# A change to a kernel

A Trainium2 kernel in raw Bass. Each change is traced through the code before it is run; then its result is given, and at the end why.

## The inputs

The reference program's inputs, by name, type and shape:

~~~text
L0_attn_x: float32 [4, 1024, 256]
L0_attn_W_DQ: float32 [256, 64]
L0_attn_W_UQ: float32 [64, 256]
L0_attn_W_QR: float32 [64, 128]
L0_attn_W_DKV: float32 [256, 64]
L0_attn_W_UK: float32 [64, 256]
L0_attn_W_UV: float32 [64, 256]
L0_attn_W_KR: float32 [256, 8]
L0_attn_W_O: float32 [256, 256]
L0_ffn_Wg: float32 [256, 8]
L0_ffn_W1: float32 [8, 256, 512]
L0_ffn_b1: float32 [8, 512]
L0_ffn_W2: float32 [8, 512, 256]
L0_ffn_b2: float32 [8, 256]
~~~

## The kernel

This version passes the check below. Parts that the changes do not touch are left out, as marked.

~~~python
from contextlib import ExitStack
import concourse.bass as bass
import numpy as np
from concourse import mybir
ALU = mybir.AluOpType
ACT = mybir.ActivationFunctionType
AX = mybir.AxisListType
F32 = mybir.dt.float32
F32R = mybir.dt.float32r
I32 = mybir.dt.int32
U32 = mybir.dt.uint32
P = 128
B, S, D = 4, 1024, 256
HEADS, DH, DR, LAT = 16, 16, 8, 64
QUAD = 32
GROUPS = HEADS // 4
TILES = S // P
CHUNK = 512
CHUNKS = S // CHUNK
DT = D // P
FIRST_CONSTS = 3
CONSTS = 11
DVE_MAIN_STEPS, DVE_LATE_STEPS = 8, 48
WEIGHT_LOADS = 2 * 8 + 2
STACK_DMAS = 8
E, TOPK, HID = 8, 2, 512
FT = HID // P
EPS = 1e-5
SCALE = float(DH + DR) ** -0.5
CLIP = 80.0
EXP_LO = float(np.exp(-CLIP * SCALE))
EXP_HI = float(np.exp(CLIP * SCALE))
TOKENS = B * S
REGION = TOKENS + P
SPARE = E * REGION
MOE_TILES = (TOKENS * TOPK + E * (P - 1)) // P + 1
assert MOE_TILES % 2 == 0
ROW = D + 2
DUMMY = 2 * P
UNITS = [(g, c, kt, hp) for g in range(GROUPS) for c in range(CHUNKS)
         for kt in range(4 * c + 4) for hp in range(2)]
NU = len(UNITS)
PER_G = NU // GROUPS
C0 = 8
LAG = 6
S_SLOTS, P_SLOTS = 3, LAG + 2
POOL_BEHIND = 1
def offset_in_chunk(c, kt):
    return max(0, kt - 4 * c) * P
def is_diag(u):
    _, c, kt, _ = UNITS[u]
    return kt >= 4 * c
def behind(b, u, k, before):
    if u >= k:
        return b, u - k
    return (b - 1, NU + u - k) if before else None
MASKS_BEFORE = [sum(is_diag(v) for v in range(u)) for u in range(NU + 1)]
N_MASK = MASKS_BEFORE[NU]
MISC = {}
def place(kind, group, positions, first=0):
    for n, i in enumerate(positions):
        assert group * PER_G + i not in MISC
        MISC[group * PER_G + i] = (kind, n + first)
PLAN = dict(proj=[1, 3, 8, 9], ot=[6, 16], at=[10, 12, 17, 20], wo=[11, 14, 19, 22], x1t=[10, 12, 14, 17], lg=[11, 13, 15, 18], x_t=[19, 20, 21, 22], rk=[11], c_t=[14, 18], kr=[19, 20, 21, 22], v=[10, 11, 12, 13])
RSTD_AT, NORM_AT, ROUTE_AT, EXP_AT, GATES_AT, POS_AT, SCATTER_AT = 24, 24, 43, 47, 51, 59, 62
for _g in range(GROUPS):
    place("proj", _g, PLAN["proj"])
    place("ot", _g, PLAN["ot"][0:1], (2 * _g + 7) % 8)
    place("ot", _g, PLAN["ot"][1:2], 2 * _g)
for _k, _g in (("at", 0), ("wo", 0), ("x1t", 1), ("lg", 1), ("x_t", 1), ("rk", 2), ("c_t", 2), ("kr", 2), ("v", 3)):
    place(_k, _g, PLAN[_k])
ACT_TAKES = ("x_t", "c_t", "v", "at", "x1t")
LATE = ("at", "wo", "x1t", "lg", "rk")
NEXT = ("x_t", "c_t", "kr", "v")
JOBS = {"proj": 16, "ot": 8, "at": 4, "wo": 4, "x1t": 4, "lg": 4, "rk": 1, "x_t": 4, "c_t": 2,
        "kr": 4, "v": 4}
PROLOGUE = ([("x_t", 0), ("x_t", 1), ("c_t", 0), ("kr", 0), ("proj", 0), ("kr", 1), ("x_t", 2), ("x_t", 3),
             ("proj", 1), ("c_t", 1), ("kr", 2), ("proj", 2), ("kr", 3), ("proj", 3)]
            + [("v", n) for n in range(4)])
EPILOGUE = [("at", 0), ("at", 1), ("wo", 0), ("wo", 1), ("ot", 7), ("at", 2), ("at", 3), ("wo", 2), ("wo", 3),
            ("x1t", 0), ("x1t", 1), ("lg", 0), ("lg", 1), ("rk", 0),
            ("x1t", 2), ("x1t", 3), ("lg", 2), ("lg", 3), ("rk", 1)]
def tiles_of(h):
    return range(TILES) if h is None else range(h * TILES // 2, (h + 1) * TILES // 2)
def span(h):
    tiles = tiles_of(h)
    return slice(tiles[0], tiles[-1] + 1)
def part(b, h, per_batch=1):
    if h is None:
        return (b + 1) * per_batch
    return b * per_batch + (h + 1) * max(per_batch // 2, 1)
class Tally:
    def __init__(self):
        self.n, self.reg, self.start, self.per, self.at = 0, None, 0, 0, 0
    def value(self):
        return self.n if self.reg is None else (self.reg - self.start) * self.per + self.n
    def next(self):
        self.n += 1
        return self.value()
    def enter(self, reg, start, per):
        self.reg, self.start, self.per, self.at = reg, start, per, self.n
    def leave(self, iterations):
        assert self.n - self.at == self.per, f"{self.n - self.at} steps in the loop"
        self.n, self.reg = self.at + iterations * self.per, None
def layer(nc, x, w_dq, w_uq, w_qr, w_dkv, w_uk, w_uv, w_kr, w_o, wg, w1, b1, w2, b2,
          c_ident, c_sel, c_rope, c_tri, c_iota, out, dbg=None):
    ctx = ExitStack()
    with ctx:
        def sem(name):
            return ctx.enter_context(nc.semaphore(name))
        psum_scope = ExitStack()
        def psum(name, shape, where=None):
            return (where or psum_scope).enter_context(nc.psum_tensor(name, shape, F32))
        x1_d = dbg[0] if dbg else nc.dram_tensor("x1_scratch", (TOKENS, D), F32).ap()
        xs_d = dbg[1] if dbg else nc.dram_tensor("expert_in_scratch", (SPARE + P, ROW), F32).ap()
        ys_d = nc.dram_tensor("expert_out_scratch", (DUMMY + TOPK * TOKENS, D), F32).ap()
        keep = ctx
        def sb(name, shape, dt=F32, where=None):
            return (where or keep).enter_context(nc.sbuf_tensor(name, shape, dt))
        ident = sb("ident", [P, P])
        iota = sb("iota", [P, MOE_TILES + 1])
# ... lines 122 to 131 left out
            x_t = sb("x_t", [P, DT, S], where=operands)
# ... lines 133 to 152 left out
        ready = {k: sem(f"{k}_in_psum") for k in JOBS}
        taken = {k: sem(f"{k}_taken") for k in JOBS}
# ... lines 155 to 164 left out
        s_w = sem("expert_weights_loaded")
        tails_ready, tables_ready = sem("tail_rows_ready"), sem("tile_tables_ready")
        tails_zero = sem("region_tails_zeroed")
        c_tab = sem("table_chain")
        c_main, c_late, c_pool = sem("dve_chain"), sem("dve_chain_late"), sem("pool_chain")
        attn_scope = ExitStack()
        A = attn_scope
        wdown = sb("wdown", [P, DT, P], where=A)
        wup = sb("wup", [P, GROUPS, 4, QUAD], where=A)
        wkr = sb("wkr", [P, DT, P], where=A)
        wuv = sb("wuv", [P, D], where=A)
        wo = sb("wo", [P, DT, D], where=A)
        wgate = sb("wgate", [P, DT, E], where=A)
        sel = sb("sel", [P, P], where=A)
        tri = sb("tri", [P, 2, P], where=A)
        rope = sb("rope", [P, S], where=A)
        x_in = sb("x_in", [P, 2, 2, D], where=A)
        c_t = sb("c_t", [P, S], where=A)
        kr_part = sb("kr_part", [P, CHUNK], where=A)
        kr = sb("kr", [P, S], where=A)
        full = sb("full", [P, 2, CHUNK], where=A)
        v_new = sb("v_new", [P, TILES, 4 * DH], where=A)
        v_aug = sb("v_aug", [P, TILES, HEADS, DH + 1], where=A)
        p_sb = sb("p_sb", [P, P_SLOTS, 2, CHUNK], where=A)
        o_t = sb("o_t", [P, 2, CHUNK], where=A)
        recip = sb("recip", [P, 4, 4], where=A)
        attn = sb("attn", [P, TILES, D], where=A)
        attn_t = sb("attn_t", [P, 2, DT, 2 * P], where=A)
        z = sb("z", [P, TILES, ROW], where=A)
        token = sb("token", [P, TILES, 1], where=A)
        scratch = attn[:].rearrange("p t d -> p (t d)")
        def piece(at, *shape):
            view = scratch[:, at:at + int(np.prod(shape))]
            return view if len(shape) == 1 else view.rearrange("p (a b) -> p a b", a=shape[0])
        NT = MOE_TILES
        EXPERT, READ = range(2)
# ... lines 201 to 210 left out
        lg = sb("lg", [P, TILES, E], where=A)
# ... lines 212 to 219 left out
        rk = sb("rk", [P, 2, TILES, E], where=A)
# ... lines 221 to 225 left out
        scores = psum("scores", [P, S_SLOTS, 2, CHUNK])
        acc = psum("acc", [P, CHUNK])
        misc = psum("misc", [P, CHUNK])
        def bank_for(kind, n, sequence):
            if sequence is None:
                return misc[:]
            i = sequence.index((kind, n)) % (2 * S_SLOTS)
            return scores[:, i // 2, i % 2, :]
# ... lines 234 to 236 left out
        with nc.Block() as block:
            @block.sync
            def _(sp):
                n = 0
                def const(dst, src):
                    nonlocal n
                    n += 1
                    sp.dma_start(dst, src).then_inc(s_first if n <= FIRST_CONSTS else s_const, 16)
                for m in range(2):
                    sp.dma_start(x_in[:, m], x_tiles[m]).then_inc(s_xin[m], 16)
                const(ident[:], c_ident)
                const(wdown[:, :, 0:LAT], w_dq.rearrange("(t p) n -> p t n", p=P))
                const(wdown[:, :, LAT:P], w_dkv.rearrange("(t p) n -> p t n", p=P))
                const(sel[:], c_sel)
                const(rope[:], c_rope)
                sp.wait_ge(s_zero, 2)
                const(wup[0:LAT, :, :, 0:DH].rearrange("p g j d -> p (g j) d"),
                      w_uq.rearrange("k (h d) -> k h d", d=DH))
                const(wup[0:LAT, :, :, DH:DH + DR].rearrange("p g j d -> p (g j) d"),
                      w_qr.rearrange("k (h d) -> k h d", d=DR))
                const(wup[LAT:P, :, :, 0:DH].rearrange("p g j d -> p (g j) d"),
                      w_uk.rearrange("k (h d) -> k h d", d=DH))
                const(wkr[:, :, DH:DH + DR], w_kr.rearrange("(t p) n -> p t n", p=P))
                const(wuv[LAT:P, :], w_uv)
                const(wo[:], w_o.rearrange("(t p) n -> p t n", p=P))
# ... lines 262 to 265 left out
                def x_in_load(b, m):
                    sp.wait_ge(ready["x_t"], b * 4 + m - 1)
                    sp.nop(nofuse=True)
                    sp.dma_start(x_in[:, m % 2], x_tiles[b * 4 + m]).then_inc(s_xin[m % 2], 16)
                def stack(b, g):
                    sp.wait_ge(s_lo, (b * GROUPS + g + 1) * 4)
                    sp.nop(nofuse=True)
                    if not (isinstance(b, int) and b * GROUPS + g < 2):
                        sp.wait_ge(s_qk, (b * GROUPS + g - 1) * PER_G)
                    for j in range(4):
                        for r in range(4):
                            q_part, k_part = r // 2, 2 + r % 2
                            sp.dma_start(stacks[QUAD * r:QUAD * (r + 1), g % 2, j].bitcast(F32),
                                         home[QUAD * j:QUAD * (j + 1), q_part:k_part + 1:k_part - q_part, :].bitcast(F32)
                                         ).then_inc(s_stack[j // 2], 16)
# ... lines 281 to 309 left out
                with sp.Fori(1, B - 1) as b:
                    body(b, True, True)
                body(B - 1, True, False)
                sp.wait_ge(s_x1st, 16 * (B - 1))
                sp.wait_ge(s_scat, 256 * (B - 1))
                sp.dma_start(z[:, :, 0:D], x_batch[B - 1]).then_inc(s_z, 16)
                sp.wait_ge(s_qk, (B - 1) * NU + 3 * PER_G)
                for e in range(E):
                    sp.dma_start(w1_sb[:, e], w1[e].rearrange("(t p) n -> p t n", p=P)).then_inc(s_w, 16)
                sp.wait_ge(ready["kr"], 4 * B)
                sp.dma_start(b2_sb[:], b2.partition_broadcast(P)).then_inc(s_w, 16)
                for i in range(2):
                    sp.wait_ge(s_stack[i], B * GROUPS * STACK_DMAS * 16)
                sp.dma_start(b1_sb[:], b1.partition_broadcast(P)).then_inc(s_w, 16)
                sp.wait_ge(s_qk, B * NU)
                for e in range(E):
                    sp.dma_start(w2_sb[:, e], w2[e].rearrange("(t p) n -> p t n", p=P)).then_inc(s_w, 16)
                sp.wait_ge(s_x1, 8 * B)
                sp.dma_start(x1_batch[B - 1], z[:, :, 0:D]).then_inc(s_x1st, 16)
# ... lines 329 to 338 left out
            def _(pe):
                last = {}
                def job(kind, n, b, sequence=None):
# ... lines 342 to 348 left out
                        for dt in range(DT):
                            for t in range(2):
                                mm = nc.tensor.transpose(misc[:, (dt * 2 + t) * P:(dt * 2 + t + 1) * P],
                                                         x_in[:, n % 2, t, dt * P:(dt + 1) * P], ident[:])
                    elif kind == "c_t":
                        pe.wait_ge(taken["x_t"], b * 4 + 2 * n + 2)
                        for dt in range(DT):
                            mm = nc.tensor.matmul(misc, wdown[:, dt, :], x_t[:, dt, n * CHUNK:(n + 1) * CHUNK],
                                                  start=dt == 0, stop=dt == DT - 1)
                    elif kind == "kr" and n % 2 == 0:
                        pe.wait_ge(taken["x_t"], b * 4 + n + 2)
                        c = n // 2
                        for dt in range(DT):
                            mm = nc.tensor.matmul(misc, wkr[:, dt, :], x_t[:, dt, c * CHUNK:(c + 1) * CHUNK],
                                                  start=dt == 0, stop=dt == DT - 1)
                    elif kind == "kr":
                        pe.wait_ge(taken["kr"], b * 4 + n)
                        mm = nc.tensor.matmul(misc, sel[:], kr_part[:], start=True, stop=True)
                    elif kind == "v":
                        pe.wait_ge(taken["c_t"], b * 2 + n // 2 + 1)
                        for t in range(2):
                            kt = 2 * n + t
                            mm = nc.tensor.matmul(misc[:, t * D:(t + 1) * D], c_t[LAT:P, kt * P:(kt + 1) * P],
                                                  wuv[LAT:P, :], start=True, stop=True)
                    elif kind == "proj":
                        g, c, is_k = n // 4, (n % 4) // 2, n % 2
                        pe.wait_ge(taken["c_t"], b * 2 + c + 1)
                        rows = slice(LAT, P) if is_k else slice(0, LAT)
                        mm = nc.tensor.matmul(misc, wup[rows, g].rearrange("p j d -> p (j d)"),
# ... lines 378 to 383 left out
                    elif kind == "at":
                        pe.wait_ge(taken["ot"], b * 8 + (7 if n < 2 else 8))
                        for dt in range(DT):
                            for t in range(2):
                                mm = nc.tensor.transpose(misc[:, (dt * 2 + t) * P:(dt * 2 + t + 1) * P],
                                                         attn[:, 2 * n + t, dt * P:(dt + 1) * P], ident[:])
                    elif kind == "wo":
                        pe.wait_ge(taken["at"], b * 4 + n + 1)
                        for t in range(2):
                            for dt in range(DT):
# ... lines 394 to 402 left out
                    elif kind == "lg":
                        pe.wait_ge(taken["x1t"], b * 4 + n + 1)
                        for t in range(2):
                            for dt in range(DT):
# ... lines 407 to 409 left out
                    elif kind == "rk":
# ... lines 411 to 413 left out
                        for a in range(2):
                            mm = nc.tensor.matmul(misc[:, a * tn * E:(a + 1) * tn * E], tri[:, a, :],
                                                  hots[:, span(h), :].rearrange("p t e -> p (t e)"),
                                                  start=True, stop=True)
                    mm.then_inc(ready[kind], 1)
                def qk(b, u):
                    g, c, kt, hp = UNITS[u]
# ... lines 421 to 425 left out
                    for a in range(2):
                        j = 2 * hp + a
                        mm = nc.tensor.matmul(scores[:, u % S_SLOTS, a, o:CHUNK],
                                              stacks[:, g % 2, j, 1, kt * P:(kt + 1) * P],
                                              stacks[:, g % 2, j, 0, c * CHUNK + o:(c + 1) * CHUNK],
                                              start=True, stop=True)
                    mm.then_inc(s_qk, 1)
                def pv(b, u):
                    g, c, kt, hp = UNITS[u]
# ... lines 435 to 445 left out
                    for j in range(4):
                        mm = nc.tensor.matmul(acc[QUAD * j:QUAD * j + DH + 1, o:CHUNK],
                                              v_aug[:, kt, 4 * g + j, :],
                                              p_sb[:, (u + j // 2) % P_SLOTS, j % 2, o:CHUNK],
                                              start=kt == 0, stop=kt == 4 * c + 3)
                    mm.then_inc(s_pv, 1)
                def body(b, late, nxt):
                    for u in range(NU):
# ... lines 454 to 477 left out
                for kind, n in PROLOGUE:
                    if (kind, n) == ("kr", 0):
                        pe.wait_ge(s_const, 16 * CONSTS)
                        pe.wait_ge(s_setup, 5)
                    job(kind, n, 0, PROLOGUE)
                for kind in ("proj", "v"):
                    pe.wait_ge(taken[kind], 4)
                last.clear()
                body(0, False, True)
# ... lines 487 to 498 left out
            def _(act):
                def exp(b, u):
                    _, c, kt, _ = UNITS[u]
                    o = offset_in_chunk(c, kt)
                    act.wait_ge(s_qk, b * NU + u + 1)
                    if not (isinstance(b, int) and b == 0 and u < P_SLOTS):
                        act.wait_ge(s_pv, b * (NU // 2) + (u - P_SLOTS) // 2 + 1)
                    nc.scalar.activation(p_sb[:, u % P_SLOTS, :, o:CHUNK], scores[:, u % S_SLOTS, :, o:CHUNK],
                                         ACT.Exp, scale=SCALE).then_inc(s_exp, 1)
                def evac(kind, n, b, sequence=None):
                    act.wait_ge(ready[kind], b * JOBS[kind] + n + 1)
                    misc = bank_for(kind, n, sequence)
                    m2 = misc.rearrange("p (a n) -> p a n", a=2)
                    if kind == "x_t":
                        if not (isinstance(b, int) and b == 0):
                            act.wait_ge(ready["kr"], b * 4)
                        to = x_t[:, :, n * 2 * P:(n + 1) * 2 * P]
                    elif kind == "c_t":
                        if not (isinstance(b, int) and b == 0):
                            act.wait_ge(ready["proj"], b * 16)
                            act.wait_ge(ready["v"], b * 4)
                        to, m2 = c_t[:, n * CHUNK:(n + 1) * CHUNK], misc
                    elif kind == "v":
                        if not (isinstance(b, int) and b == 0):
                            act.wait_ge(s_vcopy, b)
                            act.wait_ge(s_pv, (b - 1) * (NU // 2) + (GROUPS - 1) * PER_G // 2)
                        last_g = (GROUPS - 1) * 4
                        vh = m2.rearrange("p t (h d) -> p t h d", d=DH)
                        nc.scalar.copy(v_aug[:, 2 * n:2 * n + 2, 0:last_g, 0:DH], vh[:, :, 0:last_g, :])
                        to, m2 = v_new[:, 2 * n:2 * n + 2, :], m2[:, :, last_g * DH:]
                    elif kind == "at":
                        if n >= 2:
                            act.wait_ge(ready["wo"], b * 4 + n - 1)
                        else:
                            act.wait_ge(ready["ot"], b * 8 + 7)
                        to = attn_t[:, n % 2, :, :]
                    elif kind == "x1t":
                        if n >= 2:
                            act.wait_ge(ready["lg"], b * 4 + n - 1)
                        to = x1_t[:, n % 2, :, :]
                    nc.scalar.copy(to, m2).then_inc(taken[kind], 1)
                def acc_out(b, n):
                    units = PER_G * (n // 2) + (C0 if n % 2 == 0 else PER_G)
                    act.wait_ge(s_pv, (b * NU + units) // 2 if isinstance(b, int) else b * (NU // 2) + units // 2)
                    if not (isinstance(b, int) and b == 0 and n < 2):
                        act.wait_ge(ready["ot"], b * 8 + n - 1)
                    nc.scalar.copy(o_t[:, n % 2, :], acc[:]).then_inc(s_acc, 1)
                def router_exp(b, h=None):
                    act.wait_ge(s_dexp, part(b, h))
                    nc.scalar.activation(ex[:, span(h)].rearrange("p t e -> p (t e)"),
                                         dlt[:, span(h)].rearrange("p t e -> p (t e)"), ACT.Exp).then_inc(s_eexp, 1)
# ... lines 550 to 579 left out
                    if kind == "rk":
                        router_exp(B - 1, n)
            @block.vector
            def _(dve):
                main, late_t = Tally(), Tally()
                def evac(kind, n, b, sequence=None):
                    dve.wait_ge(ready[kind], b * JOBS[kind] + n + 1)
                    misc = bank_for(kind, n, sequence)
                    m2 = misc.rearrange("p (a n) -> p a n", a=2)
                    if kind == "kr" and n % 2 == 0:
                        c = n // 2
                        nc.vector.tensor_tensor(kr_part[:], misc, rope[:, c * CHUNK:(c + 1) * CHUNK],
                                                ALU.mult).then_inc(taken[kind], 1)
                    elif kind == "kr":
                        c = n // 2
                        nc.vector.tensor_copy(kr[:, c * CHUNK:(c + 1) * CHUNK], misc).then_inc(taken[kind], 1)
                    elif kind == "proj":
                        g, c, is_k = n // 4, (n % 4) // 2, n % 2
                        if not (isinstance(b, int) and b == 0 and n < 2):
                            dve.wait_ge(s_lo, b * 16 + n - 1)
                        cs = slice(c * CHUNK, (c + 1) * CHUNK)
                        if is_k:
                            dve.wait_ge(taken["kr"], b * 4 + 2 * c + 2)
                            nc.vector.tensor_tensor(full[:, 1, :], misc, kr[:, cs], ALU.add).then_inc(taken[kind], 1)
                        else:
                            nc.vector.tensor_tensor(full[:, 0, :], misc, rope[:, cs], ALU.mult).then_inc(taken[kind], 1)
                        if n % 4 == 0 and not (isinstance(b, int) and b * 4 + g == 0):
                            for i in range(2):
                                dve.wait_ge(s_stack[i], (b * GROUPS + g) * STACK_DMAS * 16)
                        dve.wait_ge(taken[kind], b * 16 + n + 1)
                        nc.vector.tensor_copy(home[:, 2 * is_k, cs], full[:, is_k, :]).then_inc(s_hi, 1)
                    elif kind == "ot":
                        g, c = n // 2, n % 2
                        m4 = misc.rearrange("p (i j r) -> p i j r", i=4, j=4)
                        if not (isinstance(b, int) and b == 0):
                            dve.wait_ge(ready["at"], (b - 1) * 4 + 2 * c + 2)
                        nc.vector.reciprocal(recip[:], m4[:, :, :, DH]).then_inc(c_main, 1)
                        dve.wait_ge(c_main, main.next())
                        nc.vector.tensor_tensor(
                            attn[:, 4 * c:4 * c + 4, g * 4 * DH:(g + 1) * 4 * DH].rearrange("p i (j d) -> p i j d", j=4),
                            m4[:, :, :, 0:DH], recip[:].unsqueeze(3).to_broadcast([P, 4, 4, DH]), ALU.mult
                        ).then_inc(taken[kind], 1)
                    elif kind == "wo":
                        dve.wait_ge(s_z, (b + 1) * 16)
                        zz = z[:, 2 * n:2 * n + 2, 0:D]
                        nc.vector.tensor_tensor(zz, m2, zz, ALU.add).then_inc(taken[kind], 1)
                        dve.wait_ge(taken[kind], b * 4 + n + 1)
                        for t in range(2 * n, 2 * n + 2):
                            nc.vector.bn_stats(stats[:, t, :], z[:, t, 0:D]).then_inc(c_late, 1)
# ... lines 629 to 633 left out
                    elif kind == "lg":
                        nc.vector.tensor_copy(lg[:, 2 * n:2 * n + 2, :],
                                              misc[:, 0:2 * E].rearrange("p (t e) -> p t e", t=2)
                                              ).then_inc(taken[kind], 1)
                    elif kind == "rk":
                        h = None if sequence is None else n
                        tn = len(tiles_of(h))
                        nc.vector.tensor_copy(rk[:, :, span(h)], misc[:, 0:2 * tn * E].rearrange(
                            "p (a t e) -> p a t e", a=2, t=tn)).then_inc(taken[kind], 1)
                def step(ins):
                    ins.then_inc(c_late, 1)
                    dve.wait_ge(c_late, late_t.next())
                def top_two(b, h=None):
                    ts, tiles = span(h), tiles_of(h)
                    sh = [P, len(tiles), E]
                    dve.wait_ge(taken["lg"], part(b, h, 4))
                    if not (isinstance(b, int) and b == 0):
                        dve.wait_ge(s_eexp, b)
                        dve.wait_ge(ready["rk"], b)
                    dve.nop(nofuse=True)
                    for t in tiles:
                        nc.vector.max(top[:, t, :], lg[:, t, :]).then_inc(c_late, 1)
                        v = late_t.next()
                    dve.wait_ge(c_late, v)
                    dve.nop(nofuse=True)
                    for t in tiles:
                        nc.vector.max_index(topi[:, t, :], top[:, t, :], lg[:, t, :]).then_inc(c_late, 1)
                        v = late_t.next()
                    nc.vector.tensor_tensor(dlt[:, ts], top[:, ts], top[:, ts, 0:1].to_broadcast(sh),
# ... lines 663 to 672 left out
                def gates_of(b, h=None):
                    ts = span(h)
                    dve.wait_ge(s_eexp, part(b, h))
                    step(nc.vector.tensor_reduce(den[:, ts].rearrange("p t o -> p (t o)"), ex[:, ts], AX.X, ALU.add))
                    step(nc.vector.reciprocal(den[:, ts], den[:, ts]))
                    step(nc.vector.tensor_tensor(gate_all[:, b, :, ts].rearrange("p k t -> p t k"), ex[:, ts, 0:TOPK],
                                                 den[:, ts].to_broadcast([P, len(tiles_of(h)), TOPK]), ALU.mult))
# ... lines 680 to 699 left out
                def norm(b, t, h=None):
                    if t == tiles_of(h)[0]:
                        dve.wait_ge(s_rstd, part(b, h))
                    nc.vector.tensor_scalar(z[:, t, 0:D], z[:, t, 0:D], mv[:, t, 0:1], rstd[:, t, :],
                                            ALU.subtract, ALU.mult).then_inc(s_x1, 1)
                def clip(b, u):
                    _, c, kt, _ = UNITS[u]
                    o = offset_in_chunk(c, kt)
                    dve.wait_ge(s_exp, b * NU + u + 1)
                    pp = p_sb[:, u % P_SLOTS, :, o:CHUNK]
                    nc.vector.tensor_scalar(pp, pp, EXP_LO, EXP_HI, ALU.max, ALU.min).then_inc(s_clip, 1)
                def v_place(b):
                    if not (isinstance(b, int) and b == 0):
                        dve.wait_ge(s_pv, b * (NU // 2))
                    dve.wait_ge(taken["v"], (b + 1) * 4)
                    nc.vector.tensor_copy(v_aug[:, :, (GROUPS - 1) * 4:, 0:DH],
                                          v_new[:].rearrange("p t (h d) -> p t h d", d=DH)).then_inc(s_vcopy, 1)
# ... lines 717 to 752 left out
                    def step(ins):
                        ins.then_inc(c_tab, 1)
                        dve.wait_ge(c_tab, steps.next())
# ... lines 756 to 834 left out
                def low_part(b, n):
                    c, is_k = (n % 4) // 2, n % 2
                    cs = slice(c * CHUNK, (c + 1) * CHUNK)
                    pool.wait_ge(s_hi, b * 16 + n + 1)
                    nc.gpsimd.tensor_tensor(home[:, 2 * is_k + 1, cs], full[:, is_k, :],
                                            home[:, 2 * is_k, cs].bitcast(F32), ALU.subtract).then_inc(s_lo, 1)
                def mask(b, u):
                    _, c, kt, _ = UNITS[u]
                    o = offset_in_chunk(c, kt)
                    pool.wait_ge(s_clip, b * NU + u + 1)
                    pool.nop(nofuse=True)
                    pp = p_sb[:, u % P_SLOTS, :, o:o + P]
                    nc.gpsimd.affine_select(out=pp, in_=pp, compare_op=ALU.is_ge, fill=0.0, base=0,
                                            pattern=[[0, 2], [1, P]], channel_multiplier=-1).then_inc(s_mask, 1)
                def rstd_of(b, h=None):
                    ts = span(h)
                    pool.wait_ge(s_stat, part(b, h, TILES))
                    pool.nop(nofuse=True)
                    nc.gpsimd.tensor_scalar(rstd[:, ts], mv[:, ts, 1:2], EPS, None, ALU.add).then_inc(c_pool, 1)
                    pool.wait_ge(c_pool, chain.next())
                    nc.gpsimd.tensor_tensor(rstd[:, ts], rstd[:, ts], expo[:, ts], ALU.pow).then_inc(s_rstd, 1)
                def scatter(b, n, h=None):
                    k, t = n % 2, n // 2
                    if t == tiles_of(h)[0] and k == 0:
                        pool.wait_ge(s_posr, part(b, h))
                        pool.wait_ge(s_x1, part(b, h, TILES))
                        pool.nop(nofuse=True)
                    nc.gpsimd.indirect_dma_start(
                        out=xs_d, out_offset=bass.IndirectOffsetOnAxis(ap=pos[:, k, t:t + 1], axis=0),
                        in_=z[:, t, :], in_offset=None).then_inc(s_scat, 16)
# ... lines 865 to 910 left out
        rows = sb("rows", [P, 2, TOPK, TILES, D])
        res = sb("res", [P, B, TILES, D])
        moe_scope = ExitStack()
        M = moe_scope
# ... lines 915 to 927 left out
        LOOP_END = MOE_TILES - 2
# ... lines 929 to 933 left out
                def load_rows(n, slot, first=False):
                    row = sp.value_load(table[0:1, READ, bass.ds(n, 1)], min_val=0, max_val=SPARE)
                    if not first:
                        sp.wait_ge(s_xsT_ps, n - 1)
                        sp.wait_ge(c_dest, 2 * n - 2)
                    sp.nop(nofuse=True)
                    sp.dma_start(xs[:, slot, :], xs_d[bass.ds(row, P), :]).then_inc(s_xs[slot], 16)
# ... lines 941 to 952 left out
                def rows_t(n, slot, first=False):
                    pe.wait_ge(s_xs[slot], 16 * (n // 2 + 1) if isinstance(n, int) else (n - slot) * 8 + 16)
                    if not first:
                        pe.wait_ge(s_xsT, n - 1)
                    for dt in range(DT):
                        mm = nc.tensor.transpose(ps_x[slot][:, dt * P:(dt + 1) * P],
                                                 xs[:, slot, dt * P:(dt + 1) * P], ident[:])
                    mm.then_inc(s_xsT_ps, 1)
                def up(n, slot, first=False):
                    e = pe.value_load(table[0:1, EXPERT, bass.ds(n, 1)], min_val=0, max_val=E - 1)
                    pe.wait_ge(s_xsT, n + 1)
                    if not first:
                        pe.wait_ge(s_h, n - 1)
                    for dt in range(DT):
                        mm = nc.tensor.matmul(ps_h[slot][:, :], xs_t[:, slot, dt, :], w1_sb[:, e, dt, :],
                                              start=dt == 0, stop=dt == DT - 1)
                    mm.then_inc(s_h_ps, 1)
                def hidden_t(n, slot, first=False):
                    pe.wait_ge(s_h, n + 1)
                    if not first:
                        pe.wait_ge(s_hT, n - 1)
                    for f in range(FT):
                        mm = nc.tensor.transpose(ps_t[slot][:, f * P:(f + 1) * P],
                                                 h[:, slot, f * P:(f + 1) * P], ident[:])
                    mm.then_inc(s_hT_ps, 1)
                def down(n, slot, first=False):
                    e = pe.value_load(table[0:1, EXPERT, bass.ds(n, 1)], min_val=0, max_val=E - 1)
                    pe.wait_ge(s_hT, n + 1)
                    if not first:
                        pe.wait_ge(s_y, n - 1)
                    for f in range(FT):
                        mm = nc.tensor.matmul(ps_y[slot][:, 0:D], h_t[:, slot, f, :], w2_sb[:, e, f, :],
                                              start=f == 0, stop=f == FT - 1)
                    mm.then_inc(s_y_ps, 1)
                rows_t(0, 0, True)
                def turn(n, slot):
                    static = isinstance(n, int)
                    if not static or n < MOE_TILES:
                        up(n, slot, static and n < 2)
                    if not static or 1 <= n <= MOE_TILES:
                        hidden_t(n - 1, 1 - slot, static and n < 3)
                    if not static or n + 1 < MOE_TILES:
                        rows_t(n + 1, 1 - slot, static and n < 1)
                    if not static or n >= 2:
                        down(n - 2, slot, static and n < 4)
# ... lines 998 to 1006 left out
                def rows_out(n, slot, first=False):
                    act.wait_ge(s_xsT_ps, n + 1)
                    if not first:
                        act.wait_ge(s_h_ps, n - 1)
                    nc.scalar.copy(xs_t[:, slot].rearrange("p t n -> p (t n)"), ps_x[slot][:, 0:D]).then_inc(s_xsT, 1)
                def relu_out(n, slot, first=False):
                    act.wait_ge(s_hT_ps, n + 1)
                    if not first:
                        act.wait_ge(s_y_ps, n - 1)
                    nc.scalar.activation(h_t[:, slot].rearrange("p t n -> p (t n)"), ps_t[slot][:, :],
                                         ACT.Relu).then_inc(s_hT, 1)
# ... lines 1018 to 1045 left out
                def expert_out(n, slot, first=False):
                    e = dve.value_load(table[0:1, EXPERT, bass.ds(n, 1)], min_val=0, max_val=E - 1)
                    dve.wait_ge(s_y_ps, n + 1)
                    if not first:
                        dve.wait_ge(s_yst[slot], (n - slot) * 8)
                    dve.wait_ge(c_dest, 2 * n + 2)
                    nc.vector.tensor_tensor(dest[:, slot], destf[:, bass.ds(n, 1)], dummy[:, slot],
                                            ALU.max).then_inc(s_dest, 1)
                    nc.vector.tensor_tensor(y[:, slot, :], ps_y[slot][:, 0:D], b2_sb[:, e, :], ALU.add).then_inc(s_y, 1)
# ... lines 1055 to 1071 left out
                def store_rows(n, slot):
                    pool.wait_ge(s_y, n + 1)
                    pool.wait_ge(s_dest, n + 1)
                    pool.nop(nofuse=True)
                    nc.gpsimd.indirect_dma_start(
                        out=ys_d, out_offset=bass.IndirectOffsetOnAxis(ap=dest[:, slot], axis=0),
                        in_=y[:, slot, :], in_offset=None).then_inc(s_yst[slot], 16)
# ... lines 1079 to 1092 left out
        F = ExitStack()
# ... lines 1094 to 1099 left out
        HALF = TILES // 2
        out_pairs = out.rearrange("(n i) (t p) d -> i n p t d", i=2, p=P)
        ys_batch = ys_d[DUMMY:DUMMY + TOPK * TOKENS, :].rearrange("(k b t p) d -> k b p t d", k=TOPK, b=B, p=P)
        FREE = 2 * TILES
        def batch_rows(b):
            return res[:].rearrange("p b t d -> p (b t) d")[:, bass.ds(b * TILES, TILES), :]
        def half(hf):
            return slice(hf * HALF, (hf + 1) * HALF)
        with nc.Block() as block:
            @block.sync
            def _(sp):
                def load(b):
                    i = b % 2
                    for hf in range(2):
                        if b >= 2:
                            sp.wait_ge(s_sum, (b - 2) * TILES + (hf + 1) * HALF)
                        for k in range(TOPK):
                            sp.dma_start(rows[:, i, k, half(hf), :], ys_batch[k, b, :, half(hf), :]
                                         ).then_inc(s_rows[i][hf], 16)
                for b in range(B):
                    load(b)
                sp.wait_ge(s_ost, 2 * B * 16)
            @block.scalar
            def _(act):
                with act.Fori(0, B // 2) as pair:
                    for i in range(2):
                        b = 2 * pair + i
                        for hf in range(2):
                            act.wait_ge(s_rs, b * 2 + hf + 1)
                            for t in range(hf * HALF, (hf + 1) * HALF):
                                nc.scalar.activation(batch_rows(b)[:, t, :], batch_rows(b)[:, t, :], ACT.Identity,
                                                     bias=shift[:, i, t, :], scale=frs[:, i, t, :]).then_inc(s_o, 1)
                            act.wait_ge(s_o, FREE + b * TILES + (hf + 1) * HALF)
                            act.nop(nofuse=True)
                            act.dma_start(out_pairs[i, pair, :, half(hf), :], batch_rows(b)[:, half(hf), :]
# ... lines 1135 to 1162 left out
            def _(dve):
                steps = Tally()
                dve.wait_ge(s_res, 16 * B * TILES)
                def sum_half(b, i, hf):
                    tiles = range(hf * HALF, (hf + 1) * HALF)
                    dve.wait_ge(s_rows[i][hf], (b - i) * 16 + 32)
                    for k, signal in enumerate((c_fin, s_sum)):
                        for t in tiles:
                            nc.vector.scalar_tensor_tensor(
                                batch_rows(b)[:, t, :], rows[:, i, k, t, :], gate_cur[:, i, k, t:t + 1],
                                batch_rows(b)[:, t, :],
                                ALU.mult, ALU.add).then_inc(signal, 1)
                            if k == 0:
                                v = steps.next()
# ... lines 1177 to 1192 left out
                                              gate_all[:, b].rearrange("p k t -> p (k t)")).then_inc(s_gate, 1)
                        dve.wait_ge(s_gate, b + 1)
                        dve.wait_ge(s_o, FREE + (b - 1) * TILES)
                        sum_half(b, i, 0)
                        sum_half(b, i, 1)
                steps.leave(B // 2)
        F.close()
def constants():
    ident = np.eye(P, dtype=np.float32)
    sel = np.zeros((P, P), np.float32)
    for d in range(DR):
        for j in range(4):
            for half in range(2):
                to = QUAD * j + DH + DR * half + d
                sel[DH + d, to] = sel[DH + DR + d, to] = 1.0
    inv = np.float32(10000.0) ** (-np.arange(0, DR, 2, dtype=np.float32) / np.float32(DR))
    ang = np.arange(S, dtype=np.float32)[:, None] * inv.astype(np.float32)
    cos, sin = np.cos(ang).T, np.sin(ang).T
    rope = np.ones((P, S), np.float32)
    for j in range(4):
        for d in range(DR):
            rope[QUAD * j + DH + d] = cos[d // 2]
            rope[QUAD * j + DH + DR + d] = sin[d // 2] if d % 2 else -sin[d // 2]
    tri = np.stack([np.triu(np.ones((P, P), np.float32), 1), np.ones((P, P), np.float32)])
    iota = np.zeros((P, MOE_TILES + 1), np.float32)
    iota[:, 0:MOE_TILES] = np.arange(MOE_TILES)
    iota[:, MOE_TILES] = np.arange(P)
    return {"ident": ident, "sel": sel, "rope": rope, "tri": tri, "iota": iota}
_INS = ["L0_attn_x", "L0_attn_W_DQ", "L0_attn_W_UQ", "L0_attn_W_QR", "L0_attn_W_DKV", "L0_attn_W_UK",
        "L0_attn_W_UV", "L0_attn_W_KR", "L0_attn_W_O", "L0_ffn_Wg", "L0_ffn_W1", "L0_ffn_b1",
        "L0_ffn_W2", "L0_ffn_b2"]
def kernel(**inputs):
    import concourse.bacc as _bacc
    from concourse.bass_utils import run_bass_kernel_spmd as _run
    nc = _bacc.Bacc("TRN2", target_bir_lowering=False, num_devices=1)
    arrays, args = {}, []
    given = {name: np.ascontiguousarray(inputs[name]) for name in _INS} | constants()
    for name, a in given.items():
        arrays[f"in_{name}_dram"] = a
        args.append(nc.dram_tensor(f"in_{name}_dram", a.shape, mybir.dt.from_np(a.dtype), kind="ExternalInput").ap())
    out = nc.dram_tensor("out_0_dram", (B, S, D), F32, kind="ExternalOutput").ap()
# ... lines 1234 to 1237 left out
~~~

## The check

Each version is built for the chip and then run in the instruction-level simulator with its race detector on. The run must end, and the outputs must be finite and agree with the reference within bounds. A version can fail by a data race, a semaphore race, a deadlock, NaN or inf, wrong values, a read of memory that it has not written, or a refusal by the build. The simulator fills memory that was never written with NaN and refuses most reads of bytes that still belong to an earlier tile.

## Change 1, to the kernel above

~~~diff
--- before.py
+++ after.py
@@ -18,8 +18,9 @@
 CHUNK = 512
 CHUNKS = S // CHUNK
 DT = D // P
+QUARTER = S // 4
 FIRST_CONSTS = 3
-CONSTS = 11
+CONSTS = 12
 DVE_MAIN_STEPS, DVE_LATE_STEPS = 8, 48
 WEIGHT_LOADS = 2 * 8 + 2
 STACK_DMAS = 8
@@ -61,7 +62,7 @@
     for n, i in enumerate(positions):
         assert group * PER_G + i not in MISC
         MISC[group * PER_G + i] = (kind, n + first)
-PLAN = dict(proj=[1, 3, 8, 9], ot=[6, 16], at=[10, 12, 17, 20], wo=[11, 14, 19, 22], x1t=[10, 12, 14, 17], lg=[11, 13, 15, 18], x_t=[19, 20, 21, 22], rk=[11], c_t=[14, 18], kr=[19, 20, 21, 22], v=[10, 11, 12, 13])
+PLAN = dict(proj=[1, 3, 8, 9], ot=[6, 16], at=[10, 12, 17, 20], wo=[11, 14, 19, 22], x1t=[10, 12, 14, 17], lg=[11, 13, 15, 18], x_t=[19, 20, 21, 22], rk=[11], c_t=[14, 18], kr=[19, 20, 22], v=[10, 11, 12, 13])
 RSTD_AT, NORM_AT, ROUTE_AT, EXP_AT, GATES_AT, POS_AT, SCATTER_AT = 24, 24, 43, 47, 51, 59, 62
 for _g in range(GROUPS):
     place("proj", _g, PLAN["proj"])
@@ -73,9 +74,9 @@
 LATE = ("at", "wo", "x1t", "lg", "rk")
 NEXT = ("x_t", "c_t", "kr", "v")
 JOBS = {"proj": 16, "ot": 8, "at": 4, "wo": 4, "x1t": 4, "lg": 4, "rk": 1, "x_t": 4, "c_t": 2,
-        "kr": 4, "v": 4}
-PROLOGUE = ([("x_t", 0), ("x_t", 1), ("c_t", 0), ("kr", 0), ("proj", 0), ("kr", 1), ("x_t", 2), ("x_t", 3),
-             ("proj", 1), ("c_t", 1), ("kr", 2), ("proj", 2), ("kr", 3), ("proj", 3)]
+        "kr": 3, "v": 4}
+PROLOGUE = ([("x_t", 0), ("x_t", 1), ("c_t", 0), ("x_t", 2), ("x_t", 3), ("c_t", 1), ("kr", 0), ("proj", 0),
+             ("kr", 1), ("proj", 1), ("kr", 2), ("proj", 2), ("proj", 3)]
             + [("v", n) for n in range(4)])
 EPILOGUE = [("at", 0), ("at", 1), ("wo", 0), ("wo", 1), ("ot", 7), ("at", 2), ("at", 3), ("wo", 2), ("wo", 3),
             ("x1t", 0), ("x1t", 1), ("lg", 0), ("lg", 1), ("rk", 0),
@@ -103,7 +104,7 @@
         assert self.n - self.at == self.per, f"{self.n - self.at} steps in the loop"
         self.n, self.reg = self.at + iterations * self.per, None
 def layer(nc, x, w_dq, w_uq, w_qr, w_dkv, w_uk, w_uv, w_kr, w_o, wg, w1, b1, w2, b2,
-          c_ident, c_sel, c_rope, c_tri, c_iota, out, dbg=None):
+          c_ident, c_sel, c_rope, c_rope_q, c_tri, c_iota, out, dbg=None):
     ctx = ExitStack()
     with ctx:
         def sem(name):
@@ -171,16 +172,17 @@
         A = attn_scope
         wdown = sb("wdown", [P, DT, P], where=A)
         wup = sb("wup", [P, GROUPS, 4, QUAD], where=A)
-        wkr = sb("wkr", [P, DT, P], where=A)
+        wkr = sb("wkr", [P, DT, QUAD], where=A)
         wuv = sb("wuv", [P, D], where=A)
         wo = sb("wo", [P, DT, D], where=A)
         wgate = sb("wgate", [P, DT, E], where=A)
         sel = sb("sel", [P, P], where=A)
         tri = sb("tri", [P, 2, P], where=A)
         rope = sb("rope", [P, S], where=A)
+        rope_q = sb("rope_q", [P, QUARTER], where=A)
         x_in = sb("x_in", [P, 2, 2, D], where=A)
         c_t = sb("c_t", [P, S], where=A)
-        kr_part = sb("kr_part", [P, CHUNK], where=A)
+        kr_part = sb("kr_part", [P, QUARTER], where=A)
         kr = sb("kr", [P, S], where=A)
         full = sb("full", [P, 2, CHUNK], where=A)
         v_new = sb("v_new", [P, TILES, 4 * DH], where=A)
@@ -249,6 +251,7 @@
                 const(wdown[:, :, LAT:P], w_dkv.rearrange("(t p) n -> p t n", p=P))
                 const(sel[:], c_sel)
                 const(rope[:], c_rope)
+                const(rope_q[:], c_rope_q)
                 sp.wait_ge(s_zero, 2)
                 const(wup[0:LAT, :, :, 0:DH].rearrange("p g j d -> p (g j) d"),
                       w_uq.rearrange("k (h d) -> k h d", d=DH))
@@ -316,7 +319,7 @@
                 sp.wait_ge(s_qk, (B - 1) * NU + 3 * PER_G)
                 for e in range(E):
                     sp.dma_start(w1_sb[:, e], w1[e].rearrange("(t p) n -> p t n", p=P)).then_inc(s_w, 16)
-                sp.wait_ge(ready["kr"], 4 * B)
+                sp.wait_ge(ready["kr"], 3 * B)
                 sp.dma_start(b2_sb[:], b2.partition_broadcast(P)).then_inc(s_w, 16)
                 for i in range(2):
                     sp.wait_ge(s_stack[i], B * GROUPS * STACK_DMAS * 16)
@@ -355,15 +358,19 @@
                         for dt in range(DT):
                             mm = nc.tensor.matmul(misc, wdown[:, dt, :], x_t[:, dt, n * CHUNK:(n + 1) * CHUNK],
                                                   start=dt == 0, stop=dt == DT - 1)
-                    elif kind == "kr" and n % 2 == 0:
-                        pe.wait_ge(taken["x_t"], b * 4 + n + 2)
-                        c = n // 2
-                        for dt in range(DT):
-                            mm = nc.tensor.matmul(misc, wkr[:, dt, :], x_t[:, dt, c * CHUNK:(c + 1) * CHUNK],
-                                                  start=dt == 0, stop=dt == DT - 1)
+                    elif kind == "kr" and n == 0:
+                        pe.wait_ge(taken["x_t"], b * 4 + 4)
+                        for j in range(4):
+                            for dt in range(DT):
+                                mm = nc.tensor.matmul(misc[QUAD * j:QUAD * (j + 1), 0:QUARTER], wkr[:, dt, :],
+                                                      x_t[:, dt, j * QUARTER:(j + 1) * QUARTER],
+                                                      start=dt == 0, stop=dt == DT - 1)
                     elif kind == "kr":
-                        pe.wait_ge(taken["kr"], b * 4 + n)
-                        mm = nc.tensor.matmul(misc, sel[:], kr_part[:], start=True, stop=True)
+                        pe.wait_ge(taken["kr"], b * 3 + 1)
+                        for i in range(2):
+                            rows = slice(QUAD * (2 * (n - 1) + i), QUAD * (2 * (n - 1) + i + 1))
+                            mm = nc.tensor.matmul(misc[:, i * QUARTER:(i + 1) * QUARTER], sel[rows, :],
+                                                  kr_part[rows, :], start=True, stop=True)
                     elif kind == "v":
                         pe.wait_ge(taken["c_t"], b * 2 + n // 2 + 1)
                         for t in range(2):
@@ -511,7 +518,7 @@
                     m2 = misc.rearrange("p (a n) -> p a n", a=2)
                     if kind == "x_t":
                         if not (isinstance(b, int) and b == 0):
-                            act.wait_ge(ready["kr"], b * 4)
+                            act.wait_ge(ready["kr"], b * 3)
                         to = x_t[:, :, n * 2 * P:(n + 1) * 2 * P]
                     elif kind == "c_t":
                         if not (isinstance(b, int) and b == 0):
@@ -586,20 +593,18 @@
                     dve.wait_ge(ready[kind], b * JOBS[kind] + n + 1)
                     misc = bank_for(kind, n, sequence)
                     m2 = misc.rearrange("p (a n) -> p a n", a=2)
-                    if kind == "kr" and n % 2 == 0:
-                        c = n // 2
-                        nc.vector.tensor_tensor(kr_part[:], misc, rope[:, c * CHUNK:(c + 1) * CHUNK],
-                                                ALU.mult).then_inc(taken[kind], 1)
+                    if kind == "kr" and n == 0:
+                        nc.vector.tensor_tensor(kr_part[:], misc[:, 0:QUARTER], rope_q[:], ALU.mult
+                                                ).then_inc(taken[kind], 1)
                     elif kind == "kr":
-                        c = n // 2
-                        nc.vector.tensor_copy(kr[:, c * CHUNK:(c + 1) * CHUNK], misc).then_inc(taken[kind], 1)
+                        nc.vector.tensor_copy(kr[:, (n - 1) * CHUNK:n * CHUNK], misc).then_inc(taken[kind], 1)
                     elif kind == "proj":
                         g, c, is_k = n // 4, (n % 4) // 2, n % 2
                         if not (isinstance(b, int) and b == 0 and n < 2):
                             dve.wait_ge(s_lo, b * 16 + n - 1)
                         cs = slice(c * CHUNK, (c + 1) * CHUNK)
                         if is_k:
-                            dve.wait_ge(taken["kr"], b * 4 + 2 * c + 2)
+                            dve.wait_ge(taken["kr"], b * 3 + c + 2)
                             nc.vector.tensor_tensor(full[:, 1, :], misc, kr[:, cs], ALU.add).then_inc(taken[kind], 1)
                         else:
                             nc.vector.tensor_tensor(full[:, 0, :], misc, rope[:, cs], ALU.mult).then_inc(taken[kind], 1)
@@ -1203,8 +1208,9 @@
     for d in range(DR):
         for j in range(4):
             for half in range(2):
-                to = QUAD * j + DH + DR * half + d
-                sel[DH + d, to] = sel[DH + DR + d, to] = 1.0
+                for of in range(0, P, QUAD):
+                    to = QUAD * j + DH + DR * half + d
+                    sel[of + DH + d, to] = sel[of + DH + DR + d, to] = 1.0
     inv = np.float32(10000.0) ** (-np.arange(0, DR, 2, dtype=np.float32) / np.float32(DR))
     ang = np.arange(S, dtype=np.float32)[:, None] * inv.astype(np.float32)
     cos, sin = np.cos(ang).T, np.sin(ang).T
@@ -1213,11 +1219,12 @@
         for d in range(DR):
             rope[QUAD * j + DH + d] = cos[d // 2]
             rope[QUAD * j + DH + DR + d] = sin[d // 2] if d % 2 else -sin[d // 2]
+    rope_q = np.concatenate([rope[0:QUAD, j * QUARTER:(j + 1) * QUARTER] for j in range(4)])
     tri = np.stack([np.triu(np.ones((P, P), np.float32), 1), np.ones((P, P), np.float32)])
     iota = np.zeros((P, MOE_TILES + 1), np.float32)
     iota[:, 0:MOE_TILES] = np.arange(MOE_TILES)
     iota[:, MOE_TILES] = np.arange(P)
-    return {"ident": ident, "sel": sel, "rope": rope, "tri": tri, "iota": iota}
+    return {"ident": ident, "sel": sel, "rope": rope, "rope_q": rope_q, "tri": tri, "iota": iota}
 _INS = ["L0_attn_x", "L0_attn_W_DQ", "L0_attn_W_UQ", "L0_attn_W_QR", "L0_attn_W_DKV", "L0_attn_W_UK",
         "L0_attn_W_UV", "L0_attn_W_KR", "L0_attn_W_O", "L0_ffn_Wg", "L0_ffn_W1", "L0_ffn_b1",
         "L0_ffn_W2", "L0_ffn_b2"]
~~~

### Trace

1. The hunks, in order.
- Constants: `QUARTER = 256`, and `CONSTS` goes from 11 to 12.
- `PLAN` drops one `kr` position ([19, 20, 22]). `JOBS["kr"]` goes from 4 to 3. `PROLOGUE` is reordered and has 17 entries.
- `layer` gains `c_rope_q`. SBUF: `wkr` becomes [P, 2, 32], `rope_q` [P, 256] is new, and `kr_part` becomes [P, 256].
- SP loads `rope_q`; its `b2` wait becomes `3 * B`.
- PE: `kr` 0 becomes eight matmuls on four column tiles. `kr` 1 and 2 become two K=32 matmuls each into one bank.
- ACT: the `x_t` wait becomes `b * 3`.
- DVE: the `kr` evacuations and the `proj` wait use new indices.
- Host: `sel` is repeated per quadrant and `rope_q` is built.

2. Does the constant count close? Printed calls before the change are `ident`, two `wdown`, `sel`, `rope`, three `wup`, `wkr`, `wuv` and `wo`, which makes 11. Three go to `s_first`, so 8 reach `s_const`. The passing value of 11 on `s_const` implies three more calls in left-out lines, which fits `wgate`, `tri` and `iota`. The new call is number 6, above `FIRST_CONSTS`, so it adds one to `s_const`, giving 12. `ident` and both `wdown` remain the first three. Closed.

3. Who writes `rope_q` before its first read? SP does, by `const(rope_q[:], c_rope_q)`. PE waits `s_const` at 192 before ("kr", 0), and DVE waits `ready["kr"]` before the multiply, so the order is transitive. The constants dictionary order `ident, sel, rope, rope_q, tri, iota` matches the signature. The concatenation has 4 × 32 = 128 rows of 256, the tile's shape. Space changes by +1024 − 768 − 1024 bytes per partition, a reduction.

4. Does the narrower `wkr` lose a used column? The load fills 16:24, and `sel` also reads rows 24 to 31. All lie below 32. The zeroing and the second half are filled in left-out lines; PE still waits `s_setup` at 5 before `kr` 0.

5. `kr` 0. For j = 0..3 the output is `misc[32j:32j+32, 0:256]`, the stationary operand is [128, 32] and the moving operand [128, 256]. `start=dt == 0` clears written bits for one bank in quadrant j only, so quadrant 0's finished sum is untouched by j = 1. These are different column tiles of one bank, and the Trainium skill's PSUM page allows those on disjoint partitions. All 128 partitions of columns 0:256 are written before DVE reads them. The wait `taken["x_t"] >= b*4+4` covers all 1024 tokens.

6. Values. `kr_part` row 32j + r holds component r for tokens 256j onward, times the matching `rope_q` rows. `kr` n = 2, i = 1 takes rows 96:128 and writes misc columns 256:512, copied to `kr[:, 512:1024]`, so tokens 768:1024 receive quarter 3. For n = 1, i = 0 it is quarter 0 at tokens 0:256. `sel` has the same ones in every quadrant. The arithmetic is right.

7. Prologue banks, index mod 6: x_t0 0, x_t1 1, c_t0 2, x_t2 3, x_t3 4, c_t1 5, kr0 0, proj0 1, kr1 2, proj1 3, kr2 4, proj2 5, proj3 0, v0 to v3 on 1 to 4. Are all free before scores begin? The last users are `proj` 2, 3 and the four `v`, and PE waits both `taken` counts at 4. The reuse wait inside `job` is left out. DVE handles kr1 before proj1, which waits `taken["kr"] >= 2`; proj3 waits 3, met by kr2. x_t2 comes earlier now, but its input load waits only `ready["x_t"] >= 1`, posted by x_t0. No cycle is visible.

8. Steady-state counts. For next batch 1: kr0 posts 4, kr1 and kr2 wait `taken["kr"] >= 4`, and `proj` c = 0 and c = 1 wait 5 and 6. The `kr` jobs sit at 19, 20, 22 of group 2, after group 2's `proj` at 1, 3, 8, 9. The next `proj` placement is group 3. With `nxt` false in the last body the total is 3 + 3·3 = 12 = 3B, matching the `b2` wait. `x_t` for batch 1 waits 3, which follows both `c_t` jobs and `kr` 0 on PE. The new gap at 21 collides with nothing.

9. Can `kr_part` be overwritten while kr2 reads it? The next write waits `ready["kr"] >= 3b+1`, posted by a matmul after kr2. The skill's TensorE page states that matmuls complete in program order. Closed for SBUF.

10. What stands between the two matmuls of `kr` 1? The first uses `sel[0:32, :]` and `kr_part[0:32, :]` and writes `misc[:, 0:256]`; the second uses rows 32:64 and writes `misc[:, 256:512]`. Both outputs span all 128 partitions of one 2 KiB bank. Their row tiles differ, starting at 0 and 32. The only increment is `mm.then_inc(ready[kind], 1)` after the loop, and no wait separates them. The single `start=True` groups have disjoint columns, so written bits do no harm. The bank access remains open.

11. Does in-order matmul completion close it? The skill's PSUM page says that different row tiles may not access one bank at the same time, that software must synchronise them, and that such pairs raise `PSUM_COLLISION` from four fp32 columns up. Here there are 256 columns. The TensorE page has matmuls on distinct row groups start about 4 ns apart, so their streams overlap. Disjoint columns do not help, since the bank and quadrants are the same. Completion order is not exclusion. `kr` 2 repeats this with rows 64:96 and 96:128.

12. Did earlier jobs already hold such a pair? The printed `v` job uses rows 64:128 for both matmuls, and each `proj` job is one K=64 matmul. `pv` varies column tiles with K=128. The pair in step 10 is a new kind of access. Operand starts 0, 32, 64 and 96 are legal for these 32-row slices, so a build refusal is not expected.

13. Forecast: counts, values, written bytes and space close. The open fault is the unsynchronised pair of row tiles in one PSUM bank, met first at prologue `kr` 1 and present on every schedule. It would be reported as a bank conflict. The remaining doubt is whether the race detector counts two TensorE writes as a conflict or takes queue order as enough; in the latter case the version passes.

Verdict before the run: it fails with a data race (chance of passing: 46 in 100).

### Result

The version failed with a data race.

~~~text
PsumBankConflict: PSUM bank conflict (core 0): PE WRITE(scores) and the earlier PE WRITE(scores) both use PSUM bank 2, partitions 0-31, and nothing orders them: the earlier instruction is PE instruction #30 and engine PE is only synchronized with PE instructions through #28. PSUM collision: two Tensor Engine matmuls from different row tiles (stationary operands at SBUF partitions 0 and 32, tiling mode 32x128) write the same PSUM bank quadrant (partitions 0-127 and 0-127) without ordering. The PE array runs different row tiles of one tiling mode concurrently; on trn2 this is NRT error 1004 (PSUM_COLLISION) at 4 or more fp32 columns per matmul and silently wrong sums at 1-2 columns.
Prior Instruction I-609 :  PE Matmult wait:S[kr_taken]>=1 out=[dt.float32@scores_set+1024:[[3072, 128], [1, 256]]] in=[dt.float32@kr_part_set:[[256, 32], [1, 256]], dt.float32@sel_set:[[128, 32], [1, 128]]] start_tensor_calc=True stop_tensor_calc=True tile_size=(32, 128) tile_position=(0, 0) 
Current Instruction I-610 :  PE Matmult out=[dt.float32@scores_set+1280:[[3072, 128], [1, 256]]] in=[dt.float32@kr_part_set+8192:[[256, 32], [1, 256]], dt.float32@sel_set+4096:[[128, 32], [1, 128]]] start_tensor_calc=True stop_tensor_calc=True tile_size=(32, 128) tile_position=(32, 0)  update:S[kr_in_psum]++1
~~~

## Trying a fix

Steps 10 and 11 found it: I-609 and I-610 are the two matmuls of prologue `kr` 1, row tiles 0 and 32 writing `scores` bank 2 at +1024 and +1280. A repair needs a counted wait on the first matmul's completion; one inside the loop also covers `kr` 2.

~~~diff
--- before.py
+++ after.py
@@ -169,4 +169,5 @@
         c_tab = sem("table_chain")
         c_main, c_late, c_pool = sem("dve_chain"), sem("dve_chain_late"), sem("pool_chain")
+        c_kr = sem("kr_row_tile_chain")
         attn_scope = ExitStack()
         A = attn_scope
@@ -372,4 +373,7 @@
                             mm = nc.tensor.matmul(misc[:, i * QUARTER:(i + 1) * QUARTER], sel[rows, :],
                                                   kr_part[rows, :], start=True, stop=True)
+                            if i == 0:
+                                mm.then_inc(c_kr, 1)
+                                pe.wait_ge(c_kr, b * 2 + n)
                     elif kind == "v":
                         pe.wait_ge(taken["c_t"], b * 2 + n // 2 + 1)
~~~

The first matmul posts `c_kr` on completion and PE waits before the second, so the row tiles cannot share the bank at once. Each batch posts twice, by `kr` 1 and `kr` 2, which gives `b * 2 + n`, and PE posts before it waits. One semaphore is added; the `ready` and `taken` counts stay. The remaining doubt is bank reuse through the left-out waits in `job`, and any fault that the early stop hid. Chance of passing: 88 in 100.

The patched version passed the check.

The patched version passed, so ordering the two row tiles is enough for the check; it was not run on a chip. The patch cures the fault: PE waits for the first matmul's completion before it issues the second. It gives up the overlap of those two matmuls, which is what the rule forbids in one bank, and keeps the rest of the change. The wait is not the only possible repair, as the text before the run has it: outputs in two different banks would not collide either. `kr` 2 is covered by the same lines, and the printed code shows no other place to mend.

## Why change 1 failed

The rule that decides the case is in the Trainium skill's PSUM page: two matmuls from different row tiles may not use one bank and quadrant at the same time, and software must order them. Before the change each selecting `kr` job was one matmul over all of `sel[:]` and `kr_part[:]`, so no second row tile existed. A chip would be harmed too: the page gives error 1004 at four or more fp32 columns.

The trace in hindsight. Steps 10 and 11 decided the case and hold. Step 7's bank for `kr` 1 agrees with the report, and step 3's byte changes recount correctly. Steps 2, 4 and 7 leaned on left-out lines: the three unprinted constants, the rest of `wkr`, and the reuse wait inside `job`. The first result settles step 13's doubt: the detector does not accept queue order between two row tiles of one tiling mode that write the same PSUM bank and quadrant. The patched version's pass shows that no further fault that the check reports was hidden behind this one.

To carry over. When a full-height matmul is cut into slices of its operands' partitions, of 32 rows or more, check whether two slices starting at different partitions write the same PSUM bank and quadrants without a wait between them, even in disjoint columns.
